# A change to a kernel

A Trainium2 kernel in Tile for eight cores. Each change is traced through the code before it is run; then its result is given, and at the end why.

## The inputs

From the reference program:

~~~python
kernel_name = 'mk_macaron_d1_jaxref_r8_a2d548'
~~~

The reference program's inputs, by name, type and shape, before any split over the cores:

~~~text
L0_attn_x: bfloat16 [16, 256, 128]
L0_attn_ln_w: bfloat16 [128]
L0_attn_ln_b: bfloat16 [128]
L0_attn_wq: bfloat16 [16, 128, 8]
L0_attn_wk: bfloat16 [16, 128, 8]
L0_attn_wv: bfloat16 [16, 128, 8]
L0_attn_wo: bfloat16 [128, 128]
L0_ffn_ln1_weight: bfloat16 [128]
L0_ffn_ln1_bias: bfloat16 [128]
L0_ffn_ln2_weight: bfloat16 [128]
L0_ffn_ln2_bias: bfloat16 [128]
L0_ffn_qkv_weight: bfloat16 [256, 128]
L0_ffn_proj_weight: bfloat16 [128, 128]
L0_ffn_router_weight: bfloat16 [128, 8]
L0_ffn_moe_w1: bfloat16 [8, 128, 512]
L0_ffn_moe_w2: bfloat16 [8, 512, 128]
~~~

## The kernel

This version passes the check below. Lines that stand in the diff are not repeated here, as marked.

~~~python
import numpy as np
import ml_dtypes
from contextlib import ExitStack
from concourse import bass, mybir
BF = mybir.dt.bfloat16
F32 = mybir.dt.float32
I32 = mybir.dt.int32
ALU = mybir.AluOpType
ACTF = mybir.ActivationFunctionType
AX = mybir.AxisListType
ET = mybir.EngineType
GROUPS = [list(range(8))]
EPS = 1e-5
NEG = -1.0e9
ISQ8 = 1.0 / (8.0 ** 0.5)
CAP = 1280.0
LO, HI = 1.0e-15, 1.0e15
LNEXP = "natural_log_exp_and_others"
def input_shard_spec():
    return {"L0_attn_x": (None, ("core_a", "core_b", "hbm"), None)}
class K:
    pass
def bc(ap, axis, n):
    u = ap.unsqueeze(axis)
    shape = list(u.shape)
    shape[axis] = n
    return u.broadcast_to(shape)
def const_table():
    p = np.arange(128)
    f = np.arange(128)
    cols = {}
    cols["ident"] = (f[None] == p[:, None])
    cols["kmask"] = ((f[None] >> 4) == ((p[:, None] >> 3) & 7))
    cols["vmask"] = ((f[None, :64] >> 3) == (p[:, None] >> 4))
    cols["cneg"] = np.where(f[None, :16] < (p[:, None] & 15), NEG, 0.0)
    cols["rmask"] = (f[None, :4] == (p[:, None] >> 5))
    i, r4, b8 = p >> 5, (p >> 3) & 3, p & 7
    t = 32 * r4 + 4 * b8 + i
    cols["tri"] = (t[:, None] <= t[None, :])
    cols["lt"] = ((f[None] >> 3) == (p[:, None] >> 3)) & (f[None] > p[:, None])
    cols["ssum"] = (f[None, :16] == (p[:, None] >> 3))
    cols["ga"] = ((f[None] >> 3) > (p[:, None] & 15))
    cols["gb"] = ((f[None] >> 3) == (p[:, None] & 15))
    cols["ones"] = np.ones((128, 1))
    cols["cm"] = (f[None, :8] > (p[:, None] >> 4))
    off, o = {}, 0
    for n, a in cols.items():
        off[n] = (o, o + a.shape[1])
        o += a.shape[1]
    return np.concatenate([np.asarray(a, np.float32) for a in cols.values()], 1).astype(ml_dtypes.bfloat16), off
def setup(k):
    nc, cp, ins = k.nc, k.const, k.ins
    tab, off = const_table()
    dram = nc.inline_tensor(tab, name="ctab")
    xt = k.work.tile([128, 4, 128], BF, name="xt")
    qk = cp.tile([128, 2, 128], BF, name="qkraw")
    ct = cp.tile([128, tab.shape[1]], BF, name="ctab_sb")
    lnb = cp.tile([128, 6], BF, name="lnb")
    pw = cp.tile([128, 128], BF, name="pwraw")
    k.wr = cp.tile([128, 8], BF, name="wr")
    k.w1 = cp.tile([128, 8, 512], BF, name="w1")
    k.w2 = cp.tile([128, 8, 4, 128], BF, name="w2")
    names = ["L0_ffn_ln1_weight", "L0_ffn_ln1_bias", "L0_ffn_ln2_weight", "L0_ffn_ln2_bias", "L0_attn_ln_w", "L0_attn_ln_b"]
    def lnload(q, j):
        q.dma_start(out=lnb[:, j : j + 1], in_=ins[names[j]].rearrange("(p o) -> p o", o=1))
    def wload(e):
        nc.sync.dma_start(out=k.w1[:, e : e + 2, :], in_=ins["L0_ffn_moe_w1"][e : e + 2].rearrange("e h f -> h e f"))
        nc.sync.dma_start(out=k.w2[:, e : e + 2, :, :], in_=ins["L0_ffn_moe_w2"][e : e + 2].rearrange("e (t p) h -> p e t h", p=128))
    nc.sync.dma_start(out=xt[:].rearrange("p a b -> p (a b)"), in_=ins["L0_attn_x"].rearrange("s (b i) h -> (s b) (i h)", i=4))
    nc.scalar.dma_start(out=ct[:], in_=dram[:, :])
    for n, (a, b) in off.items():
        setattr(k, n, ct[:, a:b])
    nc.sync.dma_start(out=qk[:], in_=ins["L0_ffn_qkv_weight"].rearrange("(a p) h -> p a h", p=128))
    lnload(nc.sync, 0)
    lnload(nc.sync, 1)
    nc.sync.dma_start(out=pw[:], in_=ins["L0_ffn_proj_weight"][:, :])
    wload(0)
    lnload(nc.sync, 2)
    lnload(nc.sync, 3)
    nc.sync.dma_start(out=k.wr[:], in_=ins["L0_ffn_router_weight"][:, :])
    for e in (2, 4, 6):
        wload(e)
    k.awo = cp.tile([128, 128], BF, name="awo")
    nc.sync.dma_start(out=k.awo[:], in_=ins["L0_attn_wo"][:, :])
    lnload(nc.sync, 4)
    lnload(nc.sync, 5)
    k.aw = []
    for n in ["L0_attn_wq", "L0_attn_wk", "L0_attn_wv"]:
        t = cp.tile([128, 16, 8], BF, name=n + "_s")
        nc.sync.dma_start(out=t[:], in_=ins[n].rearrange("h p e -> p h e"))
        k.aw.append(t[:].rearrange("p h e -> p (h e)"))
    k.wqm = cp.tile([128, 4, 128], BF, name="wqm")
    nc.gpsimd.memset(k.wqm[:], 0.0)
    for hh in range(4):
        o = k.wqm[:, hh, :].rearrange("p (g x e) -> p g x e", x=4, e=8)[:, :, hh, :]
        nc.gpsimd.tensor_copy(o, k.aw[0].rearrange("p (g x e) -> p g x e", x=4, e=8)[:, :, hh, :])
    k.wsrc = cp.tile([128, 512], BF, name="wsrc")
    nc.vector.memset(k.wsrc[:], 0.0)
    warm(k, 4, 8)
    k.ok = cp.tile([128, 12], F32, name="ok")
    k.eps = cp.tile([128, 2], F32, name="epsc")
    nc.vector.memset(k.eps[:, 0:1], EPS)
    nc.vector.memset(k.eps[:, 1:2], EPS * EPS)
    nc.scalar.preload_act_table_set(LNEXP)
    k.lnv = cp.tile([128, 6], F32, name="lnv")
    nc.gpsimd.tensor_copy(k.lnv[:, 0:2], lnb[:, 0:2])
    k.wqkv = cp.tile([128, 4, 64], BF, name="wqkv")
    def early():
        for a in range(2):
            pt = k.bank(6 + a, [128, 128], BF, "wt")
            nc.tensor.transpose(pt[:], qk[:, a, :], k.ident)
            nc.vector.tensor_copy(
                k.wqkv[:, :, 32 * a : 32 * a + 32].rearrange("p x (v d) -> p v x d", v=4),
                pt[:].rearrange("p (v x d) -> p v x d", v=4, x=4),
            )
    def late():
        nc.gpsimd.tensor_copy(k.lnv[:, 2:6], lnb[:, 2:6])
        k.wp = cp.tile([128, 2, 128], BF, name="wp")
        pwp = cp.tile([128, 2, 64], BF, name="pwperm")
        nc.gpsimd.tensor_copy(pwp[:].rearrange("p j (v d) -> p j v d", v=8), pw[:].rearrange("p (v j d) -> p j v d", v=8, j=2))
        pt = k.bank(6, [128, 2, 128], BF, "wt")
        for j in range(2):
            for p in range(2):
                nc.tensor.transpose(pt[64 * p : 64 * p + 64, j, :], pwp[:, j, :], k.ident)
        nc.scalar.copy(k.wp[:], pt[:])
        cmf = cp.tile([128, 1], F32, name="cmf")
        nc.gpsimd.tensor_copy(cmf[:], k.cm[:, bass.ds(k.pid, 1)])
        k.cmf = cmf
    def late2():
        k.gmat = cp.tile([128, 128], BF, name="gmat")
        nc.vector.scalar_tensor_tensor(k.gmat[:], k.gb, k.cmf[:], k.ga, ALU.mult, ALU.add)
    k.early, k.late, k.late2 = early, late, late2
    return xt
def warm(k, bank, n, cols=512, src=None):
    if k.safe:
        return
    t = k.bank(bank, [128, 512], F32, "warm")
    for _ in range(n):
        k.nc.tensor.matmul(t[:, 0:cols], k.wsrc[:, 0:128], (k.wsrc if src is None else src)[:, 0:cols], start=True, stop=True)
def affine_evac(k, dst, src, col, on_act):
    w, b = k.lnv[:, col : col + 1], k.lnv[:, col + 1 : col + 2]
    if on_act:
# ... lines 143 to 176 stand in the diff
    nm = wk.tile([128, 2, 2, 128], BF, name="nm", tag="nm")
    for p in range(2):
        sS = k.bank(4 + p, [128, 2, 128], F32, "sS")
        nc.tensor.matmul(sS[:], k.cmS, bc(k.ident, 1, 2), start=True, stop=False)
        for b in range(8):
            nc.tensor.matmul(
                sS[32 * (b % 4) : 32 * (b % 4) + 32, b // 4, :],
                qt[64 * p : 64 * p + 64, b].rearrange("h j s -> h (j s)"),
                kx[64 * p : 64 * p + 64, b].rearrange("h a t -> h (a t)"),
                start=False, stop=(b >= 4), tile_position=(64 * p, 32 * (b % 4)),
            )
        mx = k.small.tile([128, 2, 8], F32, name="mx", tag="mx")
        nc.vector.tensor_reduce(mx[:], sS[:].rearrange("h g (a t) -> h g a t", a=8), AX.X, ALU.max)
        for g in range(2):
            nc.vector.tensor_scalar(nm[:, p, g, :].rearrange("h (a t) -> h a t", a=8), bc(mx[:, g, :], 2, 16), -1.0, None, ALU.mult)
    return nm
def check(k, rl, col):
# ... lines 194 to 210 stand in the diff
        for p in range(2):
            T.transpose(pt[:, p, :], n[:, 2 * q + p, :], k.ident)
# ... lines 213 to 220 stand in the diff
        for x in range(2):
            for p in range(2):
                T.matmul(kvX[64 * p : 64 * p + 64, x, :], k.wqkv[:, 2 + x, :], lts[q][:, p].rearrange("h b s -> h (b s)"), start=True, stop=True)
        for x in range(2):
# ... lines 225 to 254 stand in the diff
                    kx[64 * p : 64 * p + 64, b].rearrange("h a t -> h (a t)"),
                    qts[q][64 * p : 64 * p + 64, b].rearrange("h j s -> h (j s)"),
                    start=False, stop=(b == 7 and not k.safe),
                )
            if k.safe:
                for g in range(2):
                    T.matmul(sT[:, 4 * g : 4 * g + 4, :], nm[:, p, g, :], k.ident, start=False, stop=(g == 1))
            A.activation(pT[:, p], sT[:], ACTF.Exp)
        pTs.append(pT)
    for q in range(2):
        vxt = wk.tile([128, 8, 8, 16], BF, name="vxt", tag="vxt%d" % q)
        V.tensor_tensor(vxt[:], bc(kvs[q][:, 1], 2, 8), km, ALU.mult)
        vxts.append(vxt)
    psls, psos, rls, ots = [], [], [], []
    vxs = []
    psvs = []
    for q in range(2):
        psv = k.bank(2 + q, [128, 8, 128], BF, "psv")
        for b in range(8):
            T.transpose(psv[:, b, :], vxts[q][:, b].rearrange("h a t -> h (a t)"), k.ident)
        psl = k.bank(5 if q == 0 else 7, [128, 8, 32], F32, "psl")
        for p in range(2):
            T.matmul(psl[64 * p : 64 * p + 64], k.vmask, pTs[q][:, p], start=True, stop=True)
        rl = wk.tile([128, 8, 32], F32, name="rl", tag="rl%d" % q)
        A.activation(rl[:], psl[:], ACTF.Ln)
        A.activation(rl[:], rl[:], ACTF.Exp, scale=-1.0)
        vx = wk.tile([128, 8, 128], BF, name="vx", tag="vx%d" % q)
        V.tensor_copy(vx[:], psv[:])
        rls.append(rl)
        vxs.append(vx)
    psps = [None] * 4
    def hres(i):
        psps[i] = k.bank(i, [128, 128], F32, "psp")
        T.matmul(psps[i][:], k.ident, h[:, i, :], start=True, stop=False)
    hres(0)
    hres(1)
    for q in range(2):
        pso = k.bank(4 if q == 0 else 6, [128, 8, 32], F32, "pso")
        for p in range(2):
            for b in range(8):
                T.matmul(pso[64 * p : 64 * p + 64, b, :], vxs[q][:, b, 64 * p : 64 * p + 64], pTs[q][:, p, b, :], start=True, stop=True)
        ot = wk.tile([128, 32, 8], BF, name="ot", tag="ot%d" % q)
        V.tensor_tensor(ot[:].rearrange("h m b -> h b m"), pso[:], rls[q][:], ALU.mult)
        ots.append(ot)
    hres(2)
    hres(3)
    for q in range(2):
        for p in range(2):
            i = 2 * q + p
            for j in range(2):
                T.matmul(
                    psps[i][:],
                    ots[q][64 * p : 64 * p + 64, 16 * j : 16 * j + 16, :].rearrange("h s b -> h (s b)"),
                    k.wp[64 * p : 64 * p + 64, j, :],
                    start=False, stop=(j == 1),
                )
    src2 = [t[:] for t in psps]
    mv2 = k.small.tile([128, 4, 2], F32, name="mv2", tag="mv")
    n2 = wk.tile([128, 4, 128], BF, name="n2", tag="n")
    xTs, p1s, acts = [], {}, {}
    lg = k.small.tile([128, 4, 8], F32, name="lg", tag="lg")
    acc = wk.tile([128, 4, 128], F32, name="acc", tag="acc")
    pr = []
    def h1(it):
        half, e = it // 8, it % 8
        p1s[it] = k.bank(6 if it % 2 == 0 else 4, [128, 4, 256], F32, "p1")
        for ft in range(4):
            T.matmul(p1s[it][:, ft, :], k.w1[:, e, 128 * ft : 128 * ft + 128], xTs[half], start=True, stop=True)
    def gelu(it):
        acts[it] = k.actp.tile([128, 4, 256], BF, name="act", tag="act")
        A.activation(acts[it][:], p1s[it][:], ACTF.Gelu)
    def residual(q):
# ... lines 327 to 333 stand in the diff
        affine_evac(k, xT[:], pt2[:], 2, False)
        xTs.append(xT[:].rearrange("h a b -> h (a b)"))
        if q == 0:
            residual(0)
# ... lines 338 to 355 stand in the diff
        V.max(m8[:, i, :], lg[:, i, :])
    sel = k.small.tile([128, 4, 8], BF, name="sel", tag="sel")
    V.tensor_tensor(sel[:], lg[:], m8[:, :, 1:2].broadcast_to([128, 4, 8]), ALU.is_ge)
    df = k.small.tile([128, 4], F32, name="df", tag="df")
    V.tensor_tensor(df[:], m8[:, :, 0], m8[:, :, 1], ALU.subtract)
    residual(1)
    if late2 is not None:
        late2()
    pc = k.bank(0, [128, 8], F32, "pc")
    for i in range(4):
        T.matmul(pc[0:16, :], k.ssum, sel[:, i, :], start=(i == 0), stop=(i == 3))
    cnt = wk.tile([16, 8], BF, name="cnt", tag="cnt")
    V.tensor_copy(cnt[:], pc[0:16, :])
# ... lines 369 to 375 stand in the diff
    wa = k.small.tile([128, 4, 8], F32, name="wa", tag="wa")
    V.tensor_tensor(wa[:], lg[:], m8[:, :, 0:1].broadcast_to([128, 4, 8]), ALU.is_ge)
    V.tensor_tensor(wa[:], wa[:], bc(th[:], 2, 8), ALU.mult)
    wb = k.small.tile([128, 4, 8], F32, name="wb", tag="wb")
    V.tensor_tensor(wb[:], sel[:], bc(w2h[:], 2, 8), ALU.mult)
    V.tensor_tensor(wa[:], wa[:], wb[:], ALU.add)
    pre = k.small.tile([128, 5, 8], BF, name="pre", tag="pre")
    V.memset(pre[:, 0, :], 0.0)
    for i in range(4):
        V.tensor_tensor(pre[:, i + 1, :], pre[:, i, :], sel[:, i, :], ALU.add)
    cw = k.small.tile([128, 4, 8], F32, name="cw", tag="cw")
    def weights():
        prk = k.bank(0, [128, 4, 8], F32, "prk")
        T.matmul(prk[:], k.lt, bc(pre[:, 4, :], 1, 4), start=True, stop=False)
        T.matmul(prk[:], k.ident, pre[:, 0:4, :], start=False, stop=False)
        T.matmul(prk[:], k.gmat[:], bc(cnta[:], 1, 4), start=False, stop=True)
        V.scalar_tensor_tensor(cw[:].rearrange("p a b -> p (a b)"), prk[:].rearrange("p a b -> p (a b)"), CAP, wa[:].rearrange("p a b -> p (a b)"), ALU.is_lt, ALU.mult)
    pys, outs = {}, [wk.tile([128, 2, 128], BF, name="xo", tag="xo%s%d" % (tag, q)) for q in range(2)]
    def ymm(it):
        e = it % 8
        if it < 14:
            if it % 2 == 0:
                pys[it] = k.bank(1 + (it // 2) % 3, [128, 4, 128], F32, "py")
            py = [pys[it - it % 2][:, 2 * (it % 2) + p, :] for p in range(2)]
        elif it == 14:
            py = [t[:, p, :] for t in [k.bank(2, [128, 2, 128], F32, "py")] for p in range(2)]
        else:
            py = [k.bank(b, [128, 128], F32, "py")[:] for b in (3, 0)]
        for p in range(2):
            for ft in range(4):
                T.matmul(py[p], acts[it][:, ft, 128 * p : 128 * p + 128], k.w2[:, e, ft, :], start=(ft == 0), stop=(ft == 3))
        return py
    def combine(it, py):
        half, e = it // 8, it % 8
        for p in range(2):
            i = 2 * half + p
# ... lines 412 to 426 stand in the diff
                combine(*x)
            held = []
# ... lines 429 to 434 stand in the diff
                V.tensor_scalar(bad[:], k.ok[:], 0.5, None, ALU.is_lt)
            if it == 12:
                ps = k.bank(0, [16, 12], F32, "ps")
                T.matmul(ps[:], k.ssum, bad[:], start=True, stop=True)
                bsum = wk.tile([16, 12], BF, name="bsum", tag="bsum")
                V.tensor_copy(bsum[:], ps[:])
                bada = wk.tile([128, 12], BF, name="bada", tag="bada")
                allgather(k, bada[:], bsum[:], "R p f -> S (R p) f")
            if it == 14:
                pf = k.bank(0, [1, 12], F32, "pf")
                T.matmul(pf[:], k.ones, bada[:], start=True, stop=True)
                fl = wk.tile([1, 13], F32, name="fl", tag="fl")
                V.tensor_scalar(fl[:, 0:12], pf[:], 0.5, 0.0, ALU.is_gt, ALU.max, accum_out=fl[:, 12:13])
# ... lines 448 to 520 stand in the diff
        for s in range(2):
            for r in range(4):
                ro = slice(32 * r, 32 * r + 32)
                for t in range(2):
                    nk = 128 * (t + 1)
                    pM = k.bank(5 if (r + t) % 2 == 0 else 0, [128, 4, 256], F32, "pM")
                    for hh in range(4):
                        T.matmul(pM[:, hh, 0:nk], qxs[s][ro, hh, 128 * t : 128 * t + 128], kTs[s][ro, 0:nk], start=(hh % 2 == 0), stop=False, tile_position=(32 * r, 0))
                        T.matmul(pM[:, hh, nk - 128 : nk], k.trm[:], k.ident, start=False, stop=(hh % 2 == 1))
                    V.tensor_reduce(mxa[:, 2 * s + t, 4 * r : 4 * r + 4], pM[:, :, 0:nk], AX.X, ALU.max)
        nma = wk.tile([128, 4, 16], BF, name="nma", tag="nma")
        V.tensor_scalar(nma[:], mxa[:], -1.0, None, ALU.mult)
    def shift(u, pS):
        s, r = u // 4, u % 4
        for hh in range(4):
            T.matmul(pS[:, 256 * hh : 256 * hh + 128], k.ident, k.trm[:], start=False, stop=False)
            for t in range(2):
                neg = nma[:, 2 * s + t, 4 * r + hh : 4 * r + hh + 1].broadcast_to([128, 128])
                T.matmul(pS[:, 256 * hh + 128 * t : 256 * hh + 128 * t + 128], neg, k.ident, start=False, stop=(t == 1 and hh % 2 == 1))
        for hh in range(4):
            neg = nma[:, 2 * s + 1, 4 * r + hh : 4 * r + hh + 1].broadcast_to([128, 128])
            T.matmul(pS[:, 1024 + 128 * hh : 1152 + 128 * hh], k.ident, k.trm[:], start=False, stop=False)
            T.matmul(pS[:, 1024 + 128 * hh : 1152 + 128 * hh], neg, k.ident, start=False, stop=(hh == 3))
    def scores(u):
# ... lines 545 to 551 stand in the diff
        for h2 in range(2):
            T.matmul(pS[:, 512 * h2 : 512 * h2 + 512].rearrange("p (h c) -> p h c", h=2), lhs[:, 0:128], rhs[:, 2 * h2 : 2 * h2 + 2, :], start=True, stop=not k.safe, **tp)
        T.matmul(pS[:, 1024:1536].rearrange("p (h c) -> p h c", h=4), lhs[:, 128:256], rhs[:, :, 128:256], start=True, stop=not k.safe, **tp)
# ... lines 555 to 566 stand in the diff
        eA, eB = es[u]
        V.tensor_tensor(eA[:, :, 0:128], eA[:, :, 0:128], tri, ALU.mult)
        V.tensor_tensor(eB, eB, tri, ALU.mult)
# ... lines 570 to 627 stand in the diff
    tiles = lambda ts: [t[:, p, :] for t in ts for p in range(2)]
# ... lines 629 to 637 stand in the diff
        allgather(k, every[:], f2(t[:]), "R (s b) f -> S (s R) b f", sizes={"b": 8})
        if q == 0:
            nc.sync.dma_start(out=ov[q], in_=every[:])
# ... lines 641 to 648 stand in the diff
    k = K()
    k.nc, k.tc, k.ins = nc, tc, ins
    out = outs[0]
    with ExitStack() as es:
        k.const = es.enter_context(tc.sbuf_pool(name="const", bufs=1))
        k.work = es.enter_context(tc.sbuf_pool(name="work", bufs=1))
        k.small = es.enter_context(tc.sbuf_pool(name="small", bufs=2))
        k.actp = es.enter_context(tc.sbuf_pool(name="actp", bufs=7))
        k.expp = es.enter_context(tc.sbuf_pool(name="expp", bufs=4))
        k.psum = es.enter_context(tc.psum_pool(name="psum", bufs=1))
        k.nb = 0
        def bank(b, shape, dt, name):
            k.nb += 1
            return k.psum.tile(shape, dt, name="%s_%d" % (name, k.nb), offset=2048 * b)
        k.bank = bank
        k.pid = nc.gpsimd.partition_id()
        k.safe = False
        with tc.manual_schedule(engines={ET.PE, ET.Activation, ET.DVE}):
            xt = setup(k)
            layers(k, xt, out, (k.early, k.late, k.late2))
        rerun = nc.values_load(k.flag[0:1, 0:1], min_val=0, max_val=1)
        with tc.If(rerun > 0):
            k.safe = True
            k.cmS = k.const.tile([128, 8, 16], BF, name="cmS")
            nc.vector.tensor_copy(k.cmS[:], bc(k.cneg, 1, 8))
            k.cmS = k.cmS[:].rearrange("p a s -> p (a s)")
            k.trm = k.const.tile([128, 128], BF, name="trm")
            nc.vector.tensor_scalar(k.trm[:], k.tri, -NEG, NEG, ALU.mult, ALU.add)
            layers(k, xt, out, (None, None, None))
~~~

## The check

Each version is built for the chip and then run in the instruction-level simulator with its race detector on. The run must end, and the outputs must be finite and agree with the reference within bounds. A version can fail by a data race, a semaphore race, a deadlock, NaN or inf, wrong values, a read of memory that it has not written, or a refusal by the build. The simulator fills memory that was never written with NaN and refuses most reads of bytes that still belong to an earlier tile. Tile gives a tile its slot at its first write; tiles of one tag take their slots in the order in which the code first writes them, while other ready work may be reordered; a deadlock over slots is found when the kernel is built.

## Change 1, to the kernel above

~~~diff
--- before.py
+++ after.py
@@ -143,34 +143,26 @@
         k.nc.scalar.activation(dst, src, ACTF.Identity, bias=b, scale=w)
     else:
         k.nc.vector.tensor_scalar(dst, src, w, b, ALU.mult, ALU.add)
-def layernorm(k, src, mv, n, fused, name, mid=None):
-    nc = k.nc
-    V, A = nc.vector, nc.scalar
-    j = 1 if fused else 0
-    st = k.small.tile([128, 4, 6], F32, name=name + "st", tag="st")
-    rr = k.small.tile([128, 4], F32, name=name + "rr", tag="rr")
-    def rstd(a, b):
-        A.activation(rr[:, a:b], mv[:, a:b, 1], ACTF.Ln, bias=k.eps[:, j : j + 1], scale=(1.0 + EPS) if fused else 1.0)
-        A.activation(rr[:, a:b], rr[:, a:b], ACTF.Exp, scale=-0.5)
-    def norm(i):
-        V.tensor_scalar(n[:, i, :], src[i], mv[:, i, 0:1], rr[:, i : i + 1], ALU.subtract, ALU.mult)
-    for q in range(2):
-        for p in range(2):
-            V.bn_stats(st[:, 2 * q + p, :], src[2 * q + p])
-        for p in range(2):
-            V.bn_aggr(mv[:, 2 * q + p, :], st[:, 2 * q + p, :])
-        if q == 0:
-            rstd(0, 2)
-    if mid is not None:
-        mid()
-    norm(0)
-    norm(1)
-    rstd(2, 4)
-    return rr, norm
+class LayerNorm:
+    def __init__(self, k, src, mv, n, fused, name):
+        self.k, self.src, self.mv, self.n, self.j = k, src, mv, n, 1 if fused else 0
+        self.st = k.small.tile([128, 4, 6], F32, name=name + "st", tag="st")
+        self.rr = k.small.tile([128, 4], F32, name=name + "rr", tag="rr")
+    def stats(self, q):
+        V = self.k.nc.vector
+        for i in (2 * q, 2 * q + 1):
+            V.bn_stats(self.st[:, i, :], self.src[i])
+        for i in (2 * q, 2 * q + 1):
+            V.bn_aggr(self.mv[:, i, :], self.st[:, i, :])
+    def rstd(self, q):
+        A, rr, j = self.k.nc.scalar, self.rr[:, 2 * q : 2 * q + 2], self.j
+        A.activation(rr, self.mv[:, 2 * q : 2 * q + 2, 1], ACTF.Ln, bias=self.k.eps[:, j : j + 1], scale=(1.0 + EPS) if j else 1.0)
+        A.activation(rr, rr, ACTF.Exp, scale=-0.5)
+    def norm(self, i):
+        self.k.nc.vector.tensor_scalar(self.n[:, i, :], self.src[i], self.mv[:, i, 0:1], self.rr[:, i : i + 1], ALU.subtract, ALU.mult)
 def rstd0(k, mv):
     r0 = k.small.tile([128, 4], F32, name="r0", tag="r0")
-    k.nc.scalar.activation(r0[:], mv[:, :, 1], ACTF.Ln, bias=k.eps[:, 0:1], scale=1.0)
-    k.nc.scalar.activation(r0[:], r0[:], ACTF.Exp, scale=-0.5)
+    k.nc.gpsimd.tensor_scalar(r0[:], mv[:, :, 1], EPS, -0.5, ALU.add, ALU.pow)
     return r0
 def neg_row_max(k, kx, qt):
     nc, wk = k.nc, k.work
@@ -194,17 +186,25 @@
     t = k.small.tile(list(rl.shape), F32, name="ck", tag="ck%d" % rl.shape[1])
     k.nc.vector.tensor_scalar(t[:], rl, LO, 1.0, ALU.is_gt, ALU.min, accum_out=k.ok[:, col : col + 1])
     k.nc.vector.tensor_scalar(t[:], rl, HI, 1.0, ALU.is_lt, ALU.min, accum_out=k.ok[:, col + 1 : col + 2])
-def ffn(k, xs, tag, send, early=None, late=None, late2=None):
+def ffn(k, xs, tag, send, early=None, late=None, late2=None, tail=None):
     nc, wk = k.nc, k.work
     V, A, G, T = nc.vector, nc.scalar, nc.gpsimd, nc.tensor
     mv = k.small.tile([128, 4, 2], F32, name="mv", tag="mv")
     n = wk.tile([128, 4, 128], BF, name="n", tag="n")
     if tag == "2":
-        warm(k, 5, 14, 128, src=xs[0])
-    _, norm = layernorm(k, xs, mv, n, True, "l0", mid=early)
-    norm(2)
-    norm(3)
-    warm(k, 5, 3, 256)
+        warm(k, 5, 9)
+    ln = LayerNorm(k, xs, mv, n, True, "l0")
+    ln.stats(0)
+    ln.rstd(0)
+    ln.stats(1)
+    if early is not None:
+        early()
+    ln.norm(0)
+    ln.norm(1)
+    ln.rstd(1)
+    ln.norm(2)
+    ln.norm(3)
+    warm(k, 5, 2)
     lts = []
     for q in range(2):
         pt = k.bank(q, [128, 2, 128], BF, "pt")
@@ -213,8 +213,11 @@
         lt = wk.tile([128, 2, 8, 16], BF, name="ltr", tag="ltr%d" % q)
         affine_evac(k, lt[:], pt[:].rearrange("h p (s b) -> h p b s", b=8), 0, q == 0)
         lts.append(lt)
-        warm(k, 6, 2, 256)
-    kvs, qts = [], []
+        if q == 0:
+            warm(k, 6, 1, 256)
+    km = bc(k.kmask.rearrange("h (a t) -> h a t", t=16), 1, 8)
+    cm = bc(bc(k.cneg, 1, 2), 1, 8)
+    kvs, qts, kxs, sTs = [], [], [], {}
     for q in range(2):
         kvX = k.bank(2 + q, [128, 2, 128], F32, "kvX")
         qY = k.bank(4 + q, [128, 2, 128], F32, "qY")
@@ -225,30 +228,35 @@
             for p in range(2):
                 T.matmul(qY[64 * p : 64 * p + 64, x, :], k.wqkv[:, x, :], lts[q][:, p].rearrange("h b s -> h (b s)"), start=True, stop=True)
         kv = wk.tile([128, 2, 8, 16], BF, name="kv", tag="kv%d" % q)
-        V.tensor_copy(kv[:].rearrange("h x b t -> h x (b t)"), kvX[:])
+        kvo = kv[:].rearrange("h x b t -> h x (b t)")
+        if q == 0:
+            V.tensor_copy(kvo, kvX[:])
+        else:
+            A.copy(kvo, kvX[:])
         qt = wk.tile([128, 8, 2, 16], BF, name="qt", tag="qt%d" % q)
         A.activation(qt[:].rearrange("h b j s -> h j b s"), qY[:].rearrange("h j (b s) -> h j b s", s=16), ACTF.Copy, scale=ISQ8)
+        kx = wk.tile([128, 8, 8, 16], BF, name="kx", tag="kx%d" % q)
+        V.tensor_tensor(kx[:], bc(kv[:, 0], 2, 8), km, ALU.mult)
         kvs.append(kv)
         qts.append(qt)
+        kxs.append(kx)
+    for q, p in ((0, 0), (0, 1), (1, 0), (1, 1)):
+        sTs[q, p] = k.bank((6 + p) if q == 0 else p, [128, 8, 32], F32, "sT")
+        T.matmul(sTs[q, p][:], k.ident, cm, start=True, stop=False)
     r0 = rstd0(k, mv)
     h = wk.tile([128, 4, 128], BF, name="h", tag="h")
     for i in range(4):
         G.tensor_scalar(h[:, i, :], xs[i], mv[:, i, 0:1], r0[:, i : i + 1], ALU.subtract, ALU.mult)
     if late is not None:
         late()
-    warm(k, 7, 4, 512)
-    km = bc(k.kmask.rearrange("h (a t) -> h a t", t=16), 1, 8)
-    cm = bc(bc(k.cneg, 1, 2), 1, 8)
     pTs, vxts = [], []
     for q in range(2):
-        kx = wk.tile([128, 8, 8, 16], BF, name="kx", tag="kx%d" % q)
-        V.tensor_tensor(kx[:], bc(kvs[q][:, 0], 2, 8), km, ALU.mult)
+        kx = kxs[q]
         pT = wk.tile([128, 2, 8, 32], BF, name="pT", tag="pT%d" % q)
         if k.safe:
             nm = neg_row_max(k, kx, qts[q])
         for p in range(2):
-            sT = k.bank((6 + p) if q == 0 else p, [128, 8, 32], F32, "sT")
-            T.matmul(sT[:], k.ident, cm, start=True, stop=False)
+            sT = sTs[q, p]
             for b in range(8):
                 T.matmul(
                     sT[:, b, :],
@@ -327,7 +335,7 @@
         for i in (2 * q, 2 * q + 1):
             V.scalar_tensor_tensor(acc[:, i, :], psps[i][:], 0.5, xs[i], ALU.mult, ALU.add)
     def after(q):
-        pt2 = k.bank(5 - q, [128, 2, 128], BF, "pt2")
+        pt2 = k.bank(5 if q == 0 else 1, [128, 2, 128], BF, "pt2")
         for p in range(2):
             T.transpose(pt2[:, p, :], n2[:, 2 * q + p, :], k.ident)
         xT = wk.tile([128, 2, 128], BF, name="xT", tag="xT%d" % q)
@@ -338,18 +346,25 @@
             warm(k, 7, 2, 256)
             h1(0)
             gelu(0)
+            h1(1)
+            gelu(1)
         else:
             pr.append(k.bank(0, [128, 4, 8], F32, "pr"))
             for i in range(4):
                 T.matmul(pr[0][:, i, :], xTs[i // 2][:, 128 * (i % 2) : 128 * (i % 2) + 128], k.wr[:], start=True, stop=True)
             V.tensor_copy(lg[:], pr[0][:])
-            h1(1)
     warm(k, 7, 6, 512)
-    rr2, norm2 = layernorm(k, src2, mv2, n2, False, "l2")
+    ln2 = LayerNorm(k, src2, mv2, n2, False, "l2")
+    ln2.stats(0)
+    ln2.rstd(0)
+    ln2.stats(1)
+    ln2.norm(0)
+    ln2.norm(1)
+    ln2.rstd(1)
     A.preload_act_table(ACTF.Gelu)
+    ln2.norm(2)
     after(0)
-    norm2(2)
-    norm2(3)
+    ln2.norm(3)
     after(1)
     m8 = k.small.tile([128, 4, 8], F32, name="m8", tag="m8")
     for i in range(4):
@@ -369,7 +384,9 @@
     cnta = wk.tile([128, 8], BF, name="cnta", tag="cnta")
     allgather(k, cnta[:], cnt[:], "R p f -> S (R p) f")
     th = k.small.tile([128, 4], F32, name="th", tag="th")
+    h1(2)
     A.activation(th[:], df[:], ACTF.Tanh, scale=0.5)
+    gelu(2)
     w2h = k.small.tile([128, 4], F32, name="w2h", tag="w2h")
     V.tensor_scalar(w2h[:], th[:], -0.25, 0.25, ALU.mult, ALU.add)
     V.tensor_scalar(th[:], th[:], 0.5, None, ALU.mult)
@@ -412,15 +429,14 @@
             V.scalar_tensor_tensor(outs[half][:, p, :] if e == 7 else acc[:, i, :], py[p], cw[:, i, e : e + 1], acc[:, i, :], ALU.mult, ALU.add)
         if e == 7:
             send(half, outs[half])
-    gelu(1)
     held = []
     for it in range(16):
-        if it + 2 < 16:
+        if 0 < it < 14:
             h1(it + 2)
         held.append((it, ymm(it)))
-        if it + 2 < 16:
+        if 0 < it < 14:
             gelu(it + 2)
-        if it == 5:
+        if it == 4:
             weights()
         if it >= 5 and (it % 2 == 1 or it >= 14):
             for x in held:
@@ -429,6 +445,8 @@
         if it in (7, 9) and not k.safe:
             q = it // 2 - 3
             check(k, rls[q][:].rearrange("h b m -> h (b m)"), (0 if tag == "1" else 8) + 2 * q)
+        if it == 13 and tail is not None:
+            tail()
         if tag == "2" and not k.safe:
             if it == 11:
                 bad = k.small.tile([128, 12], BF, name="bad", tag="bad")
@@ -448,73 +466,100 @@
                 k.flag = wk.tile([1, 1], I32, name="flag")
                 V.tensor_copy(k.flag[:], fl[:, 12:13])
     A.preload_act_table_set(LNEXP)
-def attention(k, xs, send):
+class AttentionState:
+    pass
+def attention_begin(k, rows):
+    a = AttentionState()
+    a.pairs = [t[:] for t in rows]
+    a.xs = [t[:, p, :] for t in rows for p in range(2)]
+    a.mv = k.small.tile([128, 4, 2], F32, name="mva", tag="mva")
+    a.n = k.work.tile([128, 4, 128], BF, name="na", tag="na")
+    a.ln = LayerNorm(k, a.xs, a.mv, a.n, True, "la")
+    a.ln.stats(0)
+    k.attn = a
+def attention(k, send):
     nc, wk = k.nc, k.work
     V, A, G, T = nc.vector, nc.scalar, nc.gpsimd, nc.tensor
-    mv = k.small.tile([128, 4, 2], F32, name="mva", tag="mv")
-    n = wk.tile([128, 4, 128], BF, name="na", tag="n")
-    warm(k, 5, 16, 128, src=xs[0])
-    _, norm = layernorm(k, xs, mv, n, True, "la")
-    norm(2)
-    norm(3)
-    warm(k, 5, 2, 512)
+    xs, mv, n, ln, pairs = k.attn.xs, k.attn.mv, k.attn.n, k.attn.ln, k.attn.pairs
+    vas = []
+    for s in range(2):
+        va = wk.tile([128, 2, 16, 9], BF, name="va", tag="va%d" % s)
+        G.memset(va[:, :, :, 8:9], 1.0)
+        vas.append(va)
+    warm(k, 5, 4)
     lts = []
-    for a in range(2):
+    def turn(a):
         pt = k.bank(a, [128, 2, 128], BF, "pta")
         for i2 in range(2):
             T.transpose(pt[:, i2, :], n[:, 2 * a + i2, :], k.ident)
         lt = wk.tile([128, 4, 2, 32], BF, name="lta", tag="ltr%d" % a)
         affine_evac(k, lt[:].rearrange("h x i c -> h i x c"), pt[:].rearrange("h i (x c) -> h i x c", c=32), 4, a == 0)
         lts.append(lt[:].rearrange("h x i c -> h x (i c)"))
-    r0 = rstd0(k, mv)
-    if not k.safe:
-        warm(k, 6, 2, 256)
     pk = k.bank(4, [128, 2, 2, 2, 64], F32, "pk")
-    pv = k.bank(0, [128, 4, 128], F32, "pv")
-    qxs, kTs, vas, kms = [], [], [], []
-    for s in range(2):
-        for a in range(2):
-            T.matmul(pk[:, s, :, a, :], k.aw[1], lts[a][:, 2 * s : 2 * s + 2, :], start=True, stop=True)
-        pq = [k.bank(2 - s, [128, 2, 2, 2, 64], F32, "pq"), k.bank(3, [128, 2, 2, 2, 64], F32, "pq")]
+    pqs = {}
+    def project(s, a):
+        if a == 0:
+            pqs[s] = [k.bank(b, [128, 2, 2, 2, 64], F32, "pq") for b in ((2, 3) if s == 0 else (1, 0))]
+        T.matmul(pk[:, s, :, a, :], k.aw[1], lts[a][:, 2 * s : 2 * s + 2, :], start=True, stop=True)
         for hh in range(4):
-            for a in range(2):
-                T.matmul(pq[hh // 2][:, hh % 2, :, a, :], k.wqm[:, hh, :], lts[a][:, 2 * s : 2 * s + 2, :], start=True, stop=True)
-        kT = wk.tile([128, 256], BF, name="kT", tag="kT%d" % s)
-        qx = wk.tile([128, 2, 512], BF, name="qx", tag="qx%d" % s)
-        f1 = lambda ap: ap.rearrange("h s t a c -> h (s t a c)")
-        A.copy(kT[:], pk[:, s].rearrange("h t a c -> h (t a c)"))
-        if s == 0:
-            V.tensor_scalar(qx[:, 0, :], f1(pq[0][:]), ISQ8, None, ALU.mult)
-            A.activation(qx[:, 1, :], f1(pq[1][:]), ACTF.Copy, scale=ISQ8)
-        else:
-            for x in range(2):
-                V.tensor_scalar(qx[:, x, :], f1(pq[x][:]), ISQ8, None, ALU.mult)
-        for t in (2 * s, 2 * s + 1):
+            T.matmul(pqs[s][hh // 2][:, hh % 2, :, a, :], k.wqm[:, hh, :], lts[a][:, 2 * s : 2 * s + 2, :], start=True, stop=True)
+    ln.rstd(0)
+    ln.norm(0)
+    ln.norm(1)
+    turn(0)
+    ln.stats(1)
+    ln.rstd(1)
+    ln.norm(2)
+    ln.norm(3)
+    project(0, 0)
+    warm(k, 6, 7)
+    turn(1)
+    project(0, 1)
+    project(1, 0)
+    project(1, 1)
+    kTs = [wk.tile([128, 256], BF, name="kT", tag="kT%d" % s) for s in range(2)]
+    qx0 = [wk.tile([128, 2, 512], BF, name="qx", tag="qx%d" % s) for s in range(2)]
+    kms = [wk.tile([128, 4, 256], BF, name="kmr", tag="kmr%d" % s) for s in range(2)]
+    qxs = [qx[:].rearrange("h x c -> h (x c)").rearrange("h (n c) -> h n c", n=4) for qx in qx0]
+    f1 = lambda ap: ap.rearrange("h s t a c -> h (s t a c)")
+    def kmask(u):
+        s, r = u // 4, u % 4
+        if u:
+            V.tensor_scalar(kms[s][:, r, :], kTs[s][:], k.rmask[:, r : r + 1], None, ALU.mult)
+    A.copy(kTs[0][:], pk[:, 0].rearrange("h t a c -> h (t a c)"))
+    V.tensor_scalar(qx0[0][:, 0, :], f1(pqs[0][0][:]), ISQ8, None, ALU.mult)
+    A.activation(qx0[0][:, 1, :], f1(pqs[0][1][:]), ACTF.Copy, scale=ISQ8)
+    kmask(1)
+    V.tensor_scalar(qx0[1][:, 0, :], f1(pqs[1][0][:]), ISQ8, None, ALU.mult)
+    A.activation(qx0[1][:, 1, :], f1(pqs[1][1][:]), ACTF.Copy, scale=ISQ8)
+    A.copy(kTs[1][:], pk[:, 1].rearrange("h t a c -> h (t a c)"))
+    kmask(2)
+    kmask(3)
+    def values():
+        pv = k.bank(3, [128, 4, 128], F32, "pv")
+        for t in range(4):
             for a in range(2):
                 T.matmul(pv[64 * a : 64 * a + 64, t, :], lts[a][:, t, :], k.aw[2], start=True, stop=True)
-        va = wk.tile([128, 2, 16, 9], BF, name="va", tag="va%d" % s)
-        G.memset(va[:, :, :, 8:9], 1.0)
-        A.copy(va[:, :, :, 0:8], pv[:, 2 * s : 2 * s + 2].rearrange("p t (h d) -> p t h d", d=8))
-        km = wk.tile([128, 4, 256], BF, name="kmr", tag="kmr%d" % s)
-        kTs.append(kT)
-        qxs.append(qx[:].rearrange("h x c -> h (x c)").rearrange("h (n c) -> h n c", n=4))
-        vas.append(va)
-        kms.append(km)
-    def kmask(u):
-        s, r = u // 4, u % 4
-        if r:
-            V.tensor_scalar(kms[s][:, r, :], kTs[s][:], k.rmask[:, r : r + 1], None, ALU.mult)
-    kmask(1)
-    kmask(2)
-    kmask(3)
-    res = wk.tile([128, 4, 128], F32, name="res", tag="res")
+        for s in range(2):
+            V.tensor_copy(vas[s][:, :, :, 0:8], pv[:, 2 * s : 2 * s + 2].rearrange("p t (h d) -> p t h d", d=8))
+    r0 = rstd0(k, mv)
+    res = wk.tile([128, 4, 128], BF, name="res", tag="h")
     for i in range(4):
         G.tensor_scalar(res[:, i, :], xs[i], mv[:, i, 0:1], r0[:, i : i + 1], ALU.subtract, ALU.mult)
-        G.tensor_tensor(res[:, i, :], res[:, i, :], xs[i], ALU.add)
     ot = wk.tile([128, 4, 2, 2, 32], BF, name="ota", tag="ota")
     tri = bc(k.tri, 1, 4)
-    pos = [k.bank(3, [128, 2, 16, 9], F32, "po"), k.bank(4, [128, 2, 16, 9], F32, "po")]
+    pos = {}
+    def pob(u):
+        if u == 7 and not k.safe:
+            if 2 not in pos:
+                pos[2] = k.bank(3, [128, 2, 4, 9], F32, "po")
+            return pos[2], 12
+        s = u // 4
+        if s not in pos:
+            pos[s] = k.bank(3 + s, [128, 2, 16, 9], F32, "po")
+        return pos[s], 0
     ons = [wk.tile([128, 2, 16, 8], BF, name="on", tag="on%d" % s) for s in range(2)]
+    rls = [wk.tile([128, 2, 16], F32, name="rla", tag="rla%d" % s) for s in range(2)]
     es = {}
     if k.safe:
         mxa = wk.tile([128, 4, 16], F32, name="mxa", tag="mxa")
@@ -545,7 +590,7 @@
         s, r = u // 4, u % 4
         qx = qxs[s]
         pS = k.bank(5 if u % 2 == 0 else 0, [128, 1536], F32, "pS")
-        if r == 0:
+        if u == 0:
             lhs, rhs, tp = kTs[s][0:32, :], qx[0:32], dict(tile_position=(0, 0))
         else:
             lhs, rhs, tp = kms[s][:, r, :], qx, {}
@@ -555,12 +600,14 @@
         if k.safe:
             shift(u, pS)
         ex = k.expp.tile([128, 1536], BF, name="ex", tag="ex")
+        eA = ex[:, 0:1024].rearrange("p (h c) -> p h c", h=4)
         if u == 7:
-            A.activation(ex[:, 0:1024], pS[:, 0:1024], ACTF.Exp)
+            pA = pS[:, 0:1024].rearrange("p (h c) -> p h c", h=4)
+            A.activation(eA[:, :, 0:128], pA[:, :, 0:128], ACTF.Exp)
             A.activation(ex[:, 1024:1536], pS[:, 1024:1536], ACTF.Exp)
+            A.activation(eA[:, :, 128:256], pA[:, :, 128:256], ACTF.Exp)
         else:
             A.activation(ex[:], pS[:], ACTF.Exp)
-        eA = ex[:, 0:1024].rearrange("p (h c) -> p h c", h=4)
         eB = ex[:, 1024:1536].rearrange("p (h c) -> p h c", h=4)
         es[u] = (eA, eB)
     def masks(u):
@@ -570,58 +617,72 @@
     def pvmm(u):
         s, r = u // 4, u % 4
         eA, eB = es[u]
-        po, va = pos[s], vas[s]
+        (po, h0), va = pob(u), vas[s]
         for hh in range(4):
             hd = 4 * r + hh
-            T.matmul(po[:, 0, hd, :], eA[:, hh, 0:128], va[:, 0, hd, :], start=True, stop=True)
+            T.matmul(po[:, 0, hd - h0, :], eA[:, hh, 0:128], va[:, 0, hd, :], start=True, stop=True)
         for hh in range(4):
             hd = 4 * r + hh
-            T.matmul(po[:, 1, hd, :], eA[:, hh, 128:256], va[:, 0, hd, :], start=True, stop=False)
-            T.matmul(po[:, 1, hd, :], eB[:, hh, :], va[:, 1, hd, :], start=False, stop=True)
-    def normalise(s, h0, h1):
-        po = pos[s]
-        rl = k.small.tile([128, 2, 16], F32, name="rla", tag="rla")
-        V.reciprocal(rl[:, :, h0:h1], po[:, :, h0:h1, 8])
-        if not k.safe:
-            check(k, rl[:].rearrange("p a b -> p (a b)"), 4 + 2 * s)
-        V.tensor_tensor(ons[s][:, :, h0:h1, :], po[:, :, h0:h1, 0:8], bc(rl[:, :, h0:h1], 3, 8), ALU.mult)
+            T.matmul(po[:, 1, hd - h0, :], eB[:, hh, :], va[:, 1, hd, :], start=True, stop=False)
+            T.matmul(po[:, 1, hd - h0, :], eA[:, hh, 128:256], va[:, 0, hd, :], start=False, stop=True)
+    def normalise(s, u, a, b):
+        po, h0 = pob(u)
+        V.reciprocal(rls[s][:, :, a:b], po[:, :, a - h0 : b - h0, 8])
+        V.tensor_tensor(ons[s][:, :, a:b, :], po[:, :, a - h0 : b - h0, 0:8], bc(rls[s][:, :, a:b], 3, 8), ALU.mult)
     def finish(s):
-        pt2 = k.bank(3 + s, [128, 2, 128], BF, "pto")
+        pt2 = k.bank(3 if s == 0 else 5, [128, 2, 128], BF, "pto")
         for t in range(2):
             T.transpose(pt2[:, t, :], ons[s][:, t].rearrange("p h d -> p (h d)"), k.ident)
         V.tensor_copy(ot[:, :, s, :, :].rearrange("p i t c -> p t i c"), pt2[:].rearrange("p t (i c) -> p t i c", i=4))
+    pws = []
+    def residual(x):
+        pws.append(k.bank(6 + x, [128, 2, 128], F32, "pwo"))
+        T.matmul(pws[x][:], k.ident, pairs[x], start=True, stop=False)
+        T.matmul(pws[x][:], k.ident, res[:, 2 * x : 2 * x + 2, :], start=False, stop=False)
     scores(0)
+    values()
     scores(1)
     for u in range(8):
         if u < 6:
             scores(u + 2)
         masks(u)
-        if u < 3:
-            kmask(u + 5)
+        if u < 4:
+            kmask(u + 4)
+        if u == 7:
+            warm(k, 5, 2)
         pvmm(u)
         if u == 4:
-            normalise(0, 0, 16)
+            normalise(0, 0, 0, 16)
         if u == 5:
             finish(0)
-    normalise(1, 0, 16)
+            warm(k, 5, 3)
+            residual(0)
+            residual(1)
+    normalise(1, 4, 0, 12)
+    normalise(1, 7, 12, 16)
+    warm(k, 0, 4, 256)
     finish(1)
+    x2s = []
     for x in range(2):
-        pw = k.bank(x, [128, 2, 128], F32, "pwo")
         for i in range(2):
-            T.matmul(pw[:, i, :], ot[:, 2 * x + i].rearrange("p s t c -> p (s t c)"), k.awo[:], start=True, stop=True)
+            T.matmul(pws[x][:, i, :], ot[:, 2 * x + i].rearrange("p s t c -> p (s t c)"), k.awo[:], start=False, stop=(i == 1))
         x2 = wk.tile([128, 2, 128], BF, name="x2", tag="x2s%d" % x)
-        V.tensor_tensor(x2[:], pw[:], res[:, 2 * x : 2 * x + 2, :], ALU.add)
-        send(x, x2)
+        (V.tensor_copy if x == 0 else A.copy)(x2[:], pws[x][:])
+        x2s.append(x2)
+    send(x2s)
+    if not k.safe:
+        for s in range(2):
+            check(k, rls[s][:].rearrange("p a b -> p (a b)"), 4 + 2 * s)
 def allgather(k, dst, src, pattern, sizes=None):
     with k.tc.collective(replica_groups=GROUPS, shared_outs=[dst], sems=1) as cc:
         (recv,) = cc.sems
         inc = cc.remote_dma_broadcast_einops(dst, src, remote_sem=recv, repeat=pattern, sizes=sizes)
         cc.wait_inc(recv, inc, acquire=[dst])
-def alltoall(k, src, dst, pattern):
-    with k.tc.collective(replica_groups=GROUPS, shared_outs=[dst], sems=1) as cc:
-        (recv,) = cc.sems
-        inc = cc.remote_dma_broadcast_einops(dst, src, remote_sem=recv, rearrange=pattern, sizes={"b": 8})
-        cc.wait_inc(recv, inc, acquire=[dst])
+def alltoall(k, moves, pattern):
+    with k.tc.collective(replica_groups=GROUPS, shared_outs=[d for _, d in moves], sems=len(moves)) as cc:
+        incs = [cc.remote_dma_broadcast_einops(d, s, remote_sem=r, rearrange=pattern, sizes={"b": 8}) for r, (s, d) in zip(cc.sems, moves)]
+        for r, inc, (_, d) in zip(cc.sems, incs, moves):
+            cc.wait_inc(r, inc, acquire=[d])
 def layers(k, xt, out, hooks):
     nc, tc = k.nc, k.tc
     f2 = lambda ap: ap.rearrange("p a b -> p (a b)")
@@ -629,9 +690,9 @@
     rows = [k.work.tile([128, 2, 128], BF, name="x1r", tag="x1r%d" % q) for q in range(2)]
     back = [k.work.tile([128, 2, 128], BF, name="x2r", tag="x2r%d" % q) for q in range(2)]
     def to_rows(q, t):
-        alltoall(k, f2(t[:]), f2(rows[q][:]), "R (S s b) f -> S (s R b) f")
-    def to_columns(q, t):
-        alltoall(k, f2(t[:]), f2(back[q][:]), "R (s S b) f -> S (R s b) f")
+        alltoall(k, [(f2(t[:]), f2(rows[q][:]))], "R (S s b) f -> S (s R b) f")
+    def to_columns(ts):
+        alltoall(k, [(f2(t[:]), f2(back[q][:])) for q, t in enumerate(ts)], "R (s S b) f -> S (R s b) f")
     ov = out.rearrange("s (r b q f) h -> q (s r) b (f h)", r=8, b=8, q=2)
     def store(q, t):
         every = k.work.tile([128, 8, 256], BF, name="every", tag="every%d" % q)
@@ -641,8 +702,8 @@
         else:
             nc.sync.dma_start(out=ov[q, :, 0:4], in_=every[:, 0:4])
             nc.scalar.dma_start(out=ov[q, :, 4:8], in_=every[:, 4:8])
-    ffn(k, [xt[:, i, :] for i in range(4)], "1", to_rows, *hooks)
-    attention(k, tiles(rows), to_columns)
+    ffn(k, [xt[:, i, :] for i in range(4)], "1", to_rows, *hooks, tail=lambda: attention_begin(k, rows))
+    attention(k, to_columns)
     ffn(k, tiles(back), "2", store)
 def kernel(tc, ins, outs):
     nc = tc.nc
~~~

### Trace

1. The diff, hunk by hunk.
- `layernorm` becomes class `LayerNorm` (tags "st", "rr"); `rstd0` moves to GpSimd with `ALU.pow`.
- `ffn` head: stats/rstd/norm written out as calls in the former order; warm calls changed.
- Projections: the `kv` copy is split between DVE and ACT; `kx` is built early; four `sT` tiles (banks 6, 7, 0, 1) are opened with the mask matmul before `rstd0`, `h` and `late()`.
- `after(1)` puts `pt2` in bank 1; `h1(1)`, `gelu(1)`, `h1(2)`, `gelu(2)` come earlier.
- The loop guard becomes `0 < it < 14`; `weights()` runs at it 4; `tail` runs at it 13.
- Attention: begin is split off; `pq` banks are 2, 3 and 1, 0; `pv` is in bank 3; u=4 gets a `kmask`; a third `po` tile is in bank 3; `pwo` uses banks 6 and 7; `res` is BF with tag "h".
- `alltoall` carries several moves with one semaphore each.

2. `LayerNorm`. For q=0, `stats(0)` writes st[0:2] and mv[0:2], and `rstd(0)` reads mv[:, 0:2, 1]. `ln.norm(0)` and `ln.norm(1)` follow. `rstd(1)` comes after `stats(1)`, then `norm(2)` and `norm(3)`. For ln2, `rstd(1)` comes before `preload_act_table(ACTF.Gelu)`, so Ln and Exp precede the Gelu table. Every read has its writer.

3. `rstd0`: (var + EPS)^-0.5 on GpSimd over SBUF [128,4]. PSUM is not touched, so the Trainium skill's rule that GpSimd cannot access PSUM is kept. The skill does not say whether `pow` is available there. The value equals the former exp(-0.5 ln(var + EPS)).

4. The FFN loop. h1 and gelu run for 0 and 1 in `after(0)`, 2 before the loop, and 3 at it=1 up to 15 at it=13. All 16 are present. p1 takes 4096 B: banks 6-7 for even it, 4-5 for odd. `p1s[1]` covers bank 5 after `affine_evac` of `pt2` in bank 5 was issued. `p1s[2]` follows `gelu(0)`. `pt2` of `after(1)` lies in bank 1, held by `psps[1]`; does a later reader remain? `residual(0)` inside `after(0)` is its last reader, so the bank is free.

5. The early masks. The new lines are:
`sTs[q, p] = k.bank((6 + p) if q == 0 else p, [128, 8, 32], F32, "sT")`
`T.matmul(sTs[q, p][:], k.ident, cm, start=True, stop=False)`.
Trip (0,0) takes bank 6, bytes 12288-13311, at its first write. (0,1) takes bank 7, (1,0) bank 0, (1,1) bank 1. The `pt` tiles in banks 0 and 1 have already been evacuated by `affine_evac`. Before the next use of the four tiles come `rstd0`, the four `h` operations and `late()`.

6. Does anything between the opening and the finishing use those banks? `late()` in `setup` is not in the diff. It does `pt = k.bank(6, [128, 2, 128], BF, "wt")`, with `offset=2048 * b` = 12288 and 512 B: the same bytes as `sTs[0, 0]`. It then issues four `nc.tensor.transpose(pt[64 * p : ...], pwp[:, j, :], k.ident)` and `nc.scalar.copy(k.wp[:], pt[:])`. For tag "1" in the first pass `late` is `k.late`, so the call is made.

7. Is `sTs[0, 0]` dead by then? No. Its accesses still to come are eight matmuls with `start=False` at q=0, p=0 and `A.activation(pT[:, p], sT[:], ACTF.Exp)`. These stand after `late()` in the code. The wt tile's first write therefore needs the bytes of a tile whose release follows accessors issued later.

8. Can the order be turned? The block is under `manual_schedule(engines={ET.PE, ET.Activation, ET.DVE})`, so PE issues in code order: mask matmuls, wt transposes, score matmuls. The first transpose waits for release of `sTs[0, 0]`. That release waits for the Exp, the Exp for the score matmuls, and those stand behind the transpose on PE. This is a cycle. In the earlier code `T.matmul(sT[:], k.ident, cm, ...)` stood after `late()`, so wt was opened and read before sT took bank 6.

9. Could another mechanism break the cycle? The tile offset is fixed, so the wt tile cannot move to another bank. `early()` also uses banks 6 and 7, but it runs before the projections and its tiles are read at once. In the rerun `late` is None, so the cycle belongs to the first pass only. If the overlap were somehow let through, the skill's PSUM page says a 2-byte transpose clears the bank's written bits and overwrites, so part of the mask would be lost from the scores. The version is broken that way too.

10. Attention banks. `pqs[1]` takes banks 1 and 0 after both `turn` calls. `pv` in bank 3 comes after `qx0[0][:, 1, :]` has read it. `po` for s=0 follows in bank 3, then `pto` at u=5, then the u=7 `po` of [128,2,4,9]. `pob(7)` gives h0=12, so heads 12-15 land at 0-3. `pwo` in banks 6 and 7 opens after `scores(6)` had its Exp issued. `kmask(4..7)` run at u=0..3, ahead of `scores(4)` at u=2 and `scores(7)` at u=5. These places close.

11. `tail` at it=13 reads only `rows[0]`, sent at it=7; `rows[1]` is only viewed. Every core sends before it waits. `to_columns` has two receive semaphores, each with its own wait. `res` under tag "h" follows the last `hres` read.

12. Weighing. The one fault is certain on every schedule: `late()` needs bank 6 while `sTs[0, 0]` holds it and still needs PE work queued behind. Slot waits are resolved at build, so the forecast is a deadlock found while building. A less likely form is an overwrite of the mask.

Verdict before the run: it deadlocks (chance of passing: 4 in 100).

### Result

The version was refused by the build.

~~~text
AssertionError: tensor_scalar on nc.gpsimd: op0=add and op1=pow must each be one of bypass, add, subtract, mult, max, min, is_equal, is_gt, is_ge, is_le, is_lt, the Pool engine's TENSOR_SCALAR op set (neuron-cc: NCC_IXCG966 "Instruction engine check failed (Pool)"; a bit-vector op pair is a Vector-engine-only form there, NCC_IBIR766). not_equal and the bit-vector ops run on nc.vector.tensor_scalar; divide, pow, mod and abs_max on neither engine's tensor_scalar
~~~

## Trying a fix

The message names `tensor_scalar` on `nc.gpsimd` with op0=add and op1=pow. Its Pool set has add but no pow, and it says that pow runs on neither engine's `tensor_scalar`. The change wrote that pair in `rstd0`: `k.nc.gpsimd.tensor_scalar(r0[:], mv[:, :, 1], EPS, -0.5, ALU.add, ALU.pow)`; no other printed line uses `ALU.pow`. VectorE's `tensor_scalar` would be refused too, so the repair here forms (var + EPS)^-0.5 by other means: the former Ln and Exp on ScalarE, both in the LNEXP set active at each call. Steps 5 to 8 show a deadlock behind this refusal: `late()` opens bank 6 while `sTs[0, 0]` awaits later PE work. Bank 4 serves `wt`: `qY` of q=0 is read by then, and `pso` comes later. The early masks stay.

~~~diff
--- before.py
+++ after.py
@@ -119,5 +119,5 @@
         pwp = cp.tile([128, 2, 64], BF, name="pwperm")
         nc.gpsimd.tensor_copy(pwp[:].rearrange("p j (v d) -> p j v d", v=8), pw[:].rearrange("p (v j d) -> p j v d", v=8, j=2))
-        pt = k.bank(6, [128, 2, 128], BF, "wt")
+        pt = k.bank(4, [128, 2, 128], BF, "wt")
         for j in range(2):
             for p in range(2):
@@ -163,5 +163,6 @@
 def rstd0(k, mv):
     r0 = k.small.tile([128, 4], F32, name="r0", tag="r0")
-    k.nc.gpsimd.tensor_scalar(r0[:], mv[:, :, 1], EPS, -0.5, ALU.add, ALU.pow)
+    k.nc.scalar.activation(r0[:], mv[:, :, 1], ACTF.Ln, bias=k.eps[:, 0:1], scale=1.0)
+    k.nc.scalar.activation(r0[:], r0[:], ACTF.Exp, scale=-0.5)
     return r0
 def neg_row_max(k, kx, qt):
~~~

No pow is left, and both ScalarE operations stand after the statistics and before the Gelu table. In bank 4 `wt` waits only for the `qt` activation of q=0, issued earlier, and its copy precedes every score Exp, so the cycle is gone. The recounted banks of the loop and of attention close. The remaining risk is another fault hidden by the early refusal, in the two-semaphore collective, the left-out lines or the bf16 residual; passing is still the likelier end. Chance of passing: 77 in 100.

The patched version passed the check.

The run confirms that the build accepts the patched lines and that this version passes the check; it was not run on a chip. The patch cures the refused form, but gives up the move of `rstd0` to GpSimd and puts its two operations back on ScalarE. The early masks stay. Calling `late()` before the `sTs` loop would be another way to make the second repair; it was not run. No run tested the bank 4 line alone, so its need is not proven.

## Why change 1 failed

The rule that decides the case comes from the message: on GpSimd, both operators of a `tensor_scalar` have to be in the Pool set. In the first pass `ffn` calls `rstd0(k, mv)` before `late()`, so the build stops ahead of the bank 6 transposes. Before the change, Ln and Exp on ScalarE did this step, and the operation was never asked of GpSimd.

The bank conflict has its own rule: of tiles placed by offset that overlap, Tile keeps the first writes in program order, each waiting for the last use of the earlier tile. No run showed that fault.

On a chip. The build refuses this version, so no program exists and nothing reaches a chip.

The trace in hindsight. Step 3 left the availability of `pow` open after checking PSUM access and the value. Step 12 then called the bank conflict "the one fault", which is false, and the verdict named a deadlock where the build refused an operator. The printed code showed a new operator on a new engine, and no other printed GpSimd line uses `pow`. The op set came with the message; the code alone could mark the line as an unproved risk, met before `late()`.

Steps 5 to 8 describe the second fault. The patched version does not have it, since `wt` is in bank 4, where the `qY` tile of q=0 is read before. That the old bank would deadlock is likely, but not run. The alternative in step 9 is also not run. Its "part of the mask" is too small by the Trainium skill's PSUM page: the transposes write all four quadrants of bank 6 and so clear the written bits of the whole bank, after which the score matmuls with `start=False` would overwrite the whole mask in `sTs[0, 0]`.

To carry over. When a change moves arithmetic to another engine, check each operator against that engine's set for that exact instruction form; a `pow` refused in GpSimd `tensor_scalar` was replaced by Ln and Exp on ScalarE in this case.
